# A change to a kernel

A Trainium2 kernel in raw Bass. Each change is traced through the code before it is run; then its result is given, and at the end why.

## The inputs

From the reference program:

~~~python
kernel_name = 'mk_seq_postln_d1_jaxref_r8_b17c87'
_drawn_inputs = setup_inputs
def setup_inputs(seed: int=0):
    np.random.seed(seed)
    _w = jnp.asarray
    def _L0_attn_setup():
        import jax, jax.numpy as jnp
        import numpy as np
        B, N, D = (8, 128, 512)
        H = 8
        HEAD_DIM = D // H
        E = HEAD_DIM // H
        key = jax.random.key(seed)
        ks = jax.random.split(key, 7)
        s = 0.02
        return {'x': jax.random.normal(ks[0], (B, N, D), dtype=jnp.float32), 'Wqk_w': jax.random.normal(ks[1], (2 * HEAD_DIM, D), dtype=jnp.float32) * s, 'Wqk_b': jnp.zeros((2 * HEAD_DIM,), dtype=jnp.float32), 'Wv_w': jax.random.normal(ks[2], (HEAD_DIM, D), dtype=jnp.float32) * s, 'Wv_b': jnp.zeros((HEAD_DIM,), dtype=jnp.float32), 'Wo_w': jax.random.normal(ks[3], (D, HEAD_DIM), dtype=jnp.float32) * s, 'Wo_b': jnp.zeros((D,), dtype=jnp.float32)}
    _L0_attn_in = _L0_attn_setup()
    def _L0_ffn_setup():
        import jax, jax.numpy as jnp
        import numpy as np
        H = 512
        I = 1792
        G = 128
        def dequant(q, s, g=G):
            O, In = q.shape
            return (q.reshape(O, In // g, g).astype(s.dtype) * s[:, :, None]).reshape(O, In)
        key = jax.random.key(seed)
        ks = jax.random.split(key, 7)
        x = jax.random.normal(ks[0], (2, 256, H), dtype=jnp.float32)
        def mk_qlinear(kq, ksc, out_d, in_d):
            q = jax.random.randint(kq, (out_d, in_d), -8, 8, dtype=jnp.int32)
            s = jax.random.uniform(ksc, (out_d, in_d // G), dtype=jnp.float32, minval=0.005, maxval=0.02)
            return (q, s)
        gate_q, gate_s = mk_qlinear(ks[1], ks[2], I, H)
        up_q, up_s = mk_qlinear(ks[3], ks[4], I, H)
        down_q, down_s = mk_qlinear(ks[5], ks[6], H, I)
        return {'x': x, 'gate_q': gate_q, 'gate_s': gate_s, 'up_q': up_q, 'up_s': up_s, 'down_q': down_q, 'down_s': down_s}
    _L0_ffn_in = _L0_ffn_setup()
    _d = {'L0_attn_x': _L0_attn_in['x'], 'L0_attn_Wqk_w': _L0_attn_in['Wqk_w'], 'L0_attn_Wqk_b': _L0_attn_in['Wqk_b'], 'L0_attn_Wv_w': _L0_attn_in['Wv_w'], 'L0_attn_Wv_b': _L0_attn_in['Wv_b'], 'L0_attn_Wo_w': _L0_attn_in['Wo_w'], 'L0_attn_Wo_b': _L0_attn_in['Wo_b'], 'L0_ffn_gate_q': _L0_ffn_in['gate_q'], 'L0_ffn_gate_s': _L0_ffn_in['gate_s'], 'L0_ffn_up_q': _L0_ffn_in['up_q'], 'L0_ffn_up_s': _L0_ffn_in['up_s'], 'L0_ffn_down_q': _L0_ffn_in['down_q'], 'L0_ffn_down_s': _L0_ffn_in['down_s']}
    _x0 = _d['L0_attn_x']
    _d['L0_attn_x'] = jax.random.normal(jax.random.fold_in(jax.random.key(seed), 1), (2, 1024, 512), dtype=_x0.dtype)
    del _x0
    return _d
def setup_inputs(seed=0):
    import zlib
    import numpy as np
    out = dict(_drawn_inputs(seed))
    spreads = {'L0_attn_Wqk_b': (0.0, 0.8), 'L0_attn_Wv_b': (0.0, 0.8), 'L0_attn_Wo_b': (0.0, 0.1)}
    factors = {'L0_attn_Wqk_w': 8.0, 'L0_attn_Wv_w': 8.0, 'L0_attn_Wo_w': 8.0}
    for name, (base, spread) in spreads.items():
        noise = np.random.default_rng([zlib.crc32(name.encode()), seed]).standard_normal(out[name].shape)
        drawn = base * np.exp(spread * noise) if base else spread * noise
        out[name] = jnp.asarray(drawn.astype(out[name].dtype))
    for name, factor in factors.items():
        out[name] = (out[name] * factor).astype(out[name].dtype)
    return out
~~~

## The kernel

This version passes the check below. Parts that the changes do not touch are left out, as marked.

~~~python
from contextlib import ExitStack
import numpy as np
import concourse.bass as bass
from concourse import mybir
ALU = mybir.AluOpType
# ... lines 6 to 12 stand in the diff
T = B * N
H, E = 8, 8
HD = H * E
I = 1792
C = D // P
G = I // P
TB = 512
# ... lines 20 to 28 stand in the diff
STEPS = NG * KT
ALL = NB * STEPS
FG = HG * BT * 2
FIRST = NB * NG * FG
AHEAD = FG + 14
TILES = NB * G
LAG = 3
NM = 6
# ... lines 37 to 43 stand in the diff
        def sb(name, shape, dt):
# ... lines 45 to 64 stand in the diff
        pbuf = sb("pbuf", [P, 4, 2 * TB], F32)
        sg = [pbuf[:, 0, k * TB:(k + 1) * TB] for k in range(2)]
        x32 = sb("x32", [P, C, D], F32)
        wqk_s = sb("wqk_s", [P, C, 2 * HD], F32)
        wv_s = sb("wv_s", [P, C, HD], F32)
# ... lines 70 to 79 left out
        ident = sb("ident", [P, P], F32)
        mhalf = sb("mhalf", [P, BT], F32)
        warm = sb("warm", [P, 1], F32)
        avt = sb("avt", [P, 2, TB], F32)
        att = sb("att", [P, BT, KR], F32)
        attT = sb("attT", [KR, TB], F32)
        rec = sb("rec", [P, BT, HG], F32)
# ... lines 87 to 93 stand in the diff
        rstd = sb("rstd", [P, BT], F32)
        ps = ctx.enter_context(nc.psum_tensor("ps", [P, 8, TB], F32))
        bank = [ps[:, k, :] for k in range(8)]
        AVB = 6
        gbank, ubank = (bank[4], bank[7]), (bank[5], bank[6])
        RING = (4, 5, 7)
        s_xt = [[sem(f"xt_loaded{k}_{c}") for c in range(C)] for k in range(2)]
        s_wqk = sem("qk_weights_loaded")
        s_bqk = sem("qk_bias_loaded")
        s_wv = sem("v_weights_loaded")
        s_wo = sem("out_weights_loaded")
        s_x = [sem(f"x_loaded{b}") for b in range(B)]
        s_gu = sem("gate_up_loaded")
# ... lines 107 to 124 stand in the diff
        s_msp = sem("maxima_split")
        s_mrow = sem("max_parts_ready")
        s_mld = [sem(f"max_rows_in_stack{g}") for g in range(NG)]
        s_scf = sem("scores_full")
        s_exp = sem("exp_done")
# ... lines 130 to 153 left out
        block = ctx.enter_context(nc.Block())
        def ring_at(n):
            first = [("first", AHEAD + 4 * n + j, 0) for j in range(4) if AHEAD + 4 * n + j < FIRST]
# ... lines 157 to 173 left out
        before = [("first", n, 0) for n in range(AHEAD)]
# ... lines 175 to 181 left out
        def ring_bank(*use):
            i = ring_index[use]
            return bank[RING[i % 3] if i < BEFORE_TAIL else (i - BEFORE_TAIL) % C]
# ... lines 185 to 189 left out
        for i, use in enumerate(ring_order):
            read_counts.append(1 + sum(reader(other) == reader(use) for other in ring_order[:i]))
        def wait_read(engine, *use):
            engine.wait_ge(s_rr[reader(use)], read_counts[ring_index[use]])
# ... lines 194 to 206 stand in the diff
            for p in range(2 * TILES):
                slots[p] = [[("ring", *use) for use in uses] for uses in ring.get(p, [[]] * C)]
                if p < HELD or len(turns) == NB:
                    continue
                if t and t % G == 0 and t // G - 1 not in turns:
# ... lines 212 to 225 left out
        def _(sp):
            def load_xt(b):
                for k in range(2):
                    if b == 0 and k == 0:
                        sp.dma_start(wqk_s[:], wqkT).then_inc(s_wqk, 16)
                    for c in range(C):
                        q0 = (2 * b + k) * TB
                        sp.dma_start(xt[k][:, c, :], xT[c, :, q0:q0 + TB]).then_inc(s_xt[k][c], 16)
                    if b == 0 and k == 0:
                        sp.dma_start(bqk_s[:], bqk).then_inc(s_bqk, 16)
# ... lines 236 to 255 stand in the diff
                sp.wait_ge(s_mrow, f + 1)
# ... lines 257 to 264 stand in the diff
            sp.dma_start(ds_s[:], ds).then_inc(s_sc, 16)
            max_rows(1)
# ... lines 267 to 274 stand in the diff
                max_rows(f)
            for blk in range(NB - 1):
                sp.wait_ge(s_res, BT * (blk + 1))
                sp.dma_start(out[blk * BT:(blk + 1) * BT].rearrange("t p n -> p t n"),
                             x1[:, blk * BT:(blk + 1) * BT, :]).then_inc(s_out, 16)
            for t in range(T // P - BT, T // P):
                sp.wait_ge(s_res, t + 1)
                sp.dma_start(out[t], x1[:, t, :]).then_inc(s_out, 16)
            sp.wait_ge(s_out, 16 * (NB - 1 + BT))
        @block.gpsimd
        def _(pool):
            nc.gpsimd.memset(ident[:], 0.0).then_inc(s_id, 1)
# ... lines 287 to 335 stand in the diff
                nc.gpsimd.tensor_tensor(x1t[u][:, 1, c, :], x32[:, c, :], x1t[u][:, 0, c, :], ALU.subtract)\
                  .then_inc(s_lo, 1)
            def apply(n, done):
                pool.wait_ge(s_rstd, n + 1)
                for t in range(BT):
                    x1_t = x1[:, (n % NB) * BT + t, :]
                    nc.gpsimd.tensor_scalar(x1_t, x1_t, mv[:, t, 0:1], rstd[:, t:t + 1], ALU.subtract, ALU.mult)\
                      .then_inc(done, 1)
            for u in range(NB - 1):
                inverse(u)
# ... lines 346 to 356 stand in the diff
                    pool.wait_ge(s_df[C - 1], t - NM + 1)
                nc.gpsimd.tensor_copy(mparts[:, 0, t % NM, :], sg[t % 2]).then_inc(s_mh, 1)
                pool.wait_ge(s_mh, t + 1)
                nc.gpsimd.tensor_tensor(mparts[:, 1, t % NM, :], sg[t % 2], mparts[:, 0, t % NM, :], ALU.subtract)\
# ... lines 361 to 372 left out
                        inverse(NB + blk)
                        apply(NB + blk, s_res)
            for k in range(BT):
# ... lines 376 to 394 stand in the diff
                    act.wait_ge(s_scf, pi + 1)
# ... lines 396 to 402 stand in the diff
                    act.wait_ge(s_rf, ring_count("avT", f - 2, 0))
                nc.scalar.activation(avt[:, f % 2, :], bank[AVB], ACT.Copy).then_inc(s_ave, 1)
            def x1_high(u, c):
                act.wait_ge(s_rf, ring_count("x1T", u, c))
                if u == 2:
                    act.wait_ge(s_av, 2 * STEPS)
                nc.scalar.activation(x1t[u][:, 0, c, :], ring_bank("x1T", u, c), ACT.Copy).then_inc(s_hi, 1)
                if u:
                    act.wait_ge(s_lo, C * (u - 1) + c + 1)
                nc.scalar.activation(x32[:, c, :], ring_bank("x1T", u, c), ACT.Copy).then_inc(s_rr["act"], 1)
            def att_out(u):
                act.wait_ge(s_rf, ring_count("attT", u, 0))
                nc.scalar.activation(attT[:], ring_bank("attT", u, 0)[0:KR, :], ACT.Copy).then_inc(s_rr["act"], 1)
            def ring_use(kind, u, k):
                if kind == "x1T":
                    x1_high(u, k)
                if kind == "attT":
                    att_out(u)
# ... lines 421 to 428 stand in the diff
                    av_out(n // KT - 1)
                for use in ring_at(n):
                    ring_use(*use)
            av_out(NB * NG - 1)
            act.wait_ge(s_ratio, 2)
            act.wait_ge(s_av, ALL)
# ... lines 435 to 444 left out
            def down_out(t, c):
                blk, i = divmod(t, G)
                act.wait_ge(s_df[c], t + 1)
                if i < G - 1:
                    dst, scl = bank[c], dr[:, c, i:i + 1]
                else:
                    dst, scl = y[:, blk % 2, c, :], ds_s[:, c, i:i + 1]
                    if blk >= 2:
                        act.wait_ge(s_tf, BT * (blk - 1))
                nc.scalar.activation(dst, bank[c], ACT.Copy, scale=scl).then_inc(s_dr[c], 1)
            def slot(p, k):
# ... lines 456 to 460 left out
            for p in range(PERIODS):
# ... lines 462 to 472 left out
                slot(p, 3)
        @block.tensor
        def _(pe):
            def projections(b):
                def qk(k, c):
# ... lines 478 to 483 stand in the diff
                def v(c):
                    for k in range(2):
                        mm = nc.tensor.matmul(bank[2][k * HD:(k + 1) * HD, :], wv_s[:, c, :], xt[k][:, c, :],
                                              start=(c == 0), stop=(c == C - 1))
                    if c == C - 1:
# ... lines 489 to 516 stand in the diff
                    wait_read(pe, *ring_order[i - 3])
                if (kind, u, k) == tail[0]:
                    pe.wait_ge(s_exp, 2 * ALL)
                if i >= BEFORE_TAIL + C:
                    wait_read(pe, *ring_order[i - C])
                dst = ring_bank(kind, u, k)
# ... lines 523 to 525 left out
                if kind == "M":
                    pe.wait_ge(s_mxc, u + 1)
                    mm = nc.tensor.transpose(dst[0:HG * BT, 0:P], mx[:, u % 2, :], ident[:])
                elif kind == "avT":
                    pe.wait_ge(s_ave, u + 1)
                    for t in range(BT):
                        mm = nc.tensor.transpose(dst[:, t * P:(t + 1) * P], avt[:, u % 2, t * P:(t + 1) * P], ident[:])
                elif kind == "attT":
                    wait_read(pe, "avT", NG * u + 1, 0)
                    for t in range(BT):
                        mm = nc.tensor.transpose(dst[0:KR, t * P:(t + 1) * P], att[:, t, :], ident[:])
                elif kind == "wo":
# ... lines 538 to 540 left out
                    mm = nc.tensor.matmul(dst, attT[:, k * P:(k + 1) * P], wo_s[:], start=True, stop=True)
                else:
                    pe.wait_ge(s_x1, BT * (u + 1))
                    for t in range(BT):
                        mm = nc.tensor.transpose(dst[:, t * P:(t + 1) * P], x1[:, u * BT + t, k * P:(k + 1) * P],
                                                 ident[:])
                mm.then_inc(s_rf, 1)
            def scores(n, pair):
                u, s = divmod(n, STEPS)
                g, kt = divmod(s, KT)
# ... lines 551 to 565 stand in the diff
                g, kt = divmod(s, KT)
                b = u * TB // N
                pe.wait_ge(s_exp, 2 * n + 2)
                if n == 0:
                    pe.wait_ge(s_vc, 2 * B)
                if kt == 0 and n:
                    pe.wait_ge(s_ave, n // KT)
                for j in range(HG):
                    mm = nc.tensor.matmul(bank[AVB][j * VC:(j + 1) * VC, :], vst[b][:, kt, g * HG + j, :],
                                          pbuf[:, (2 * n + j // 2) % 4, (j % 2) * TB:(j % 2 + 1) * TB],
                                          start=(kt == 0), stop=(kt == KT - 1))
                mm.then_inc(s_av, 1)
# ... lines 578 to 591 stand in the diff
                late = max(1, len(uses) - (2 if len(uses) >= 4 else 0))
                scores(n, 0)
                for use in uses[0:1]:
                    ring_use(*use)
# ... lines 596 to 603 left out
            def gate(t, c):
# ... lines 605 to 607 left out
                for a in range(2):
                    mm = nc.tensor.matmul(gbank[t % 2], wg[:, c, i * P:(i + 1) * P], x1t[blk][:, a, c, :],
                                          start=(c == 0 and a == 0), stop=(a == 1), skip_group_check=True)
                mm.then_inc(s_gf[t % 2], 1)
            def up(t, c):
# ... lines 613 to 615 left out
                elif t == 1:
                    pe.wait_ge(s_ave, NB * NG)
                for a in range(2):
                    mm = nc.tensor.matmul(ubank[t % 2], wu[:, c, i * P:(i + 1) * P], x1t[blk][:, a, c, :],
                                          start=(c == 0 and a == 0), stop=(a == 1), skip_group_check=True)
                mm.then_inc(s_uf[t % 2], 1)
            def down(t, c):
# ... lines 623 to 625 left out
                if t == 0 and c == 0:
                    pe.wait_ge(s_dq, 32)
# ... lines 628 to 632 left out
                for a in range(2):
                    mm = nc.tensor.matmul(bank[c], wd[:, i, c * P:(c + 1) * P], mparts[:, a, t % NM, :],
                                          start=(i == 0 and a == 0), stop=(a == 1), skip_group_check=True)
                mm.then_inc(s_df[c], 1)
            def turn(blk, k):
                for c in range(C):
                    if k == 0:
                        pe.wait_ge(s_dr[c], G * (blk + 1))
                    mm = nc.tensor.transpose(bank[k][:, c * P:(c + 1) * P], y[:, blk % 2, c, k * P:(k + 1) * P],
                                             ident[:])
                mm.then_inc(s_tf, 1)
            def slot(p, k):
# ... lines 645 to 653 left out
            for p in range(PERIODS):
                if p < TILES and p % G == 0:
                    pe.wait_ge(s_hi, C * (p // G + 1))
                    pe.wait_ge(s_lo, C * (p // G + 1))
# ... lines 658 to 664 left out
        def _(dve):
            nc.vector.memset(mhalf[:], -0.5).then_inc(s_const, 1)
            nc.vector.memset(att[:], 0.0).then_inc(s_zero, 1)
            nc.vector.memset(arena[:, 2:4, :], 0.0).then_inc(s_zero, 1)
            dve.wait_ge(s_zero, 2)
# ... lines 670 to 695 stand in the diff
            def combine(f):
                wait_read(dve, "first", (f + 1) * FG - 1, 0)
                if f >= 2:
                    dve.wait_ge(s_rf, ring_count("M", f - 2, 0))
                nc.vector.tensor_tensor(mx[:, f % 2, :], mxh[:, f % 2, :, 0], mxh[:, f % 2, :, 1], ALU.max)\
                  .then_inc(s_mxc, 1)
# ... lines 702 to 708 stand in the diff
                nc.vector.tensor_tensor(mres[:, 0, :], rows, mp[:, f % 2, 0, :], ALU.subtract).then_inc(s_rr["dve"], 1)
                wait_read(dve, "M", f, 0)
                nc.vector.tensor_copy(mp[:, f % 2, 1, :], mres[:, 0, :]).then_inc(s_msp, 1)
                dve.wait_ge(s_msp, 3 * f + 2)
                nc.vector.tensor_tensor(mres[:, 1, :], mres[:, 0, :], mp[:, f % 2, 1, :], ALU.subtract)\
                  .then_inc(s_msp, 1)
                dve.wait_ge(s_msp, 3 * f + 3)
                nc.vector.tensor_copy(mp[:, f % 2, 2, :], mres[:, 1, :]).then_inc(s_mrow, 1)
            def normalise(f):
                dve.wait_ge(s_rf, ring_count("avT", f, 0))
                g = f % NG
                src = ring_bank("avT", f, 0).rearrange("p (t h v) -> p t h v", t=BT, h=HG)
                nc.vector.reciprocal(rec[:], src[:, :, :, E]).then_inc(s_rec, 1)
                dve.wait_ge(s_rec, f + 1)
                dst = att[:, :, g * HG * E:(g + 1) * HG * E].rearrange("p t (h e) -> p t h e", h=HG)
                nc.vector.tensor_tensor(dst, src[:, :, :, 0:E], rec[:].unsqueeze(3).to_broadcast([P, BT, HG, E]),
                                        ALU.mult).then_inc(s_rr["dve"], 1)
            def add_attention(u, t):
                dve.wait_ge(s_rf, ring_count("wo", u, t))
                if t == 0:
                    dve.wait_ge(s_x[u * TB // N], 16)
                x1_t = x1[:, u * BT + t, :]
                nc.vector.tensor_tensor(x1_t, ring_bank("wo", u, t), x1_t, ALU.add).then_inc(s_rr["dve"], 1)
# ... lines 732 to 742 left out
            def scale_ratios():
                dve.wait_ge(s_sc, 48)
                nc.vector.tensor_tensor(small[:], scales[:], scales[:], ALU.mult).then_inc(s_raw, 1)
                dve.wait_ge(s_raw, 1)
                nc.vector.tensor_scalar(small[:], small[:], TINY * TINY / 4, TINY, ALU.is_lt, ALU.mult).then_inc(s_raw, 1)
# ... lines 748 to 750 left out
                nc.vector.reciprocal(small[:], scales[:]).then_inc(s_raw, 1)
                dve.wait_ge(s_raw, 4)
                for first, last, n in ((0, 2 * G * C, C), (2 * G * C, 3 * G * C, G)):
                    own, after, to = [tile[:, first:last].rearrange("p (a n) -> p a n", n=n)
# ... lines 755 to 763 stand in the diff
                    if (u + 1) % FG == 0:
                        combine(u // FG)
                elif kind == "M":
                    split_max(u)
                elif kind == "avT":
                    normalise(u)
                elif kind == "wo":
# ... lines 771 to 777 stand in the diff
                    ring_use(*use)
                if n > STEPS and n % STEPS == 8:
                    mean_variance(n // STEPS - 1)
# ... lines 781 to 788 left out
            def product(t):
                dve.wait_ge(s_uf[t % 2], C * (t // 2 + 1))
                dve.wait_ge(s_gs[t % 2], C * (t // 2 + 1))
                nc.vector.scalar_tensor_tensor(out=sg[t % 2], in0=ubank[t % 2], scalar=us_s[:, t % G, C - 1:C],
                                               in1=sg[t % 2], op0=ALU.mult, op1=ALU.mult).then_inc(s_us[t % 2], 1)
            def down_out(t, c):
                blk, i = divmod(t, G)
                dve.wait_ge(s_df[c], t + 1)
                if i < G - 1:
                    dst, scl = bank[c], dr[:, c, i:i + 1]
                else:
                    dst, scl = y[:, blk % 2, c, :], ds_s[:, c, i:i + 1]
                    if blk >= 2:
                        dve.wait_ge(s_tf, BT * (blk - 1))
                nc.vector.tensor_scalar(dst, bank[c], scl, None, ALU.mult).then_inc(s_dr[c], 1)
            def add_result(blk, k):
                n = BT * blk + k
                dve.wait_ge(s_tf, n + 1)
                nc.vector.tensor_tensor(x1[:, n, :], bank[k], x1[:, n, :], ALU.add).then_inc(s_tr, 1)
            def result_stats(blk, k):
                n = BT * blk + k
                dve.wait_ge(s_tr, n + 1)
                nc.vector.bn_stats(st[:, k, :], x1[:, n, :]).then_inc(s_bn, 1)
            def slot(p, k):
# ... lines 813 to 847 left out
            for k in range(BT):
                x1_t = x1[:, (NB - 1) * BT + k, :]
                dve.wait_ge(s_rstd, 2 * NB + k)
                nc.vector.tensor_scalar(x1_t, x1_t, mv[:, k, 0:1], rstd[:, k:k + 1], ALU.subtract, ALU.mult)\
                  .then_inc(s_res, 1)
def kernel(L0_attn_x, L0_attn_Wqk_w, L0_attn_Wqk_b, L0_attn_Wv_w, L0_attn_Wv_b, L0_attn_Wo_w, L0_attn_Wo_b,
           L0_ffn_gate_q, L0_ffn_gate_s, L0_ffn_up_q, L0_ffn_up_s, L0_ffn_down_q, L0_ffn_down_s):
    import concourse.bacc as bacc
# ... lines 856 to 863 stand in the diff
    wo[HD] = np.asarray(L0_attn_Wo_b)
    arrays = {
        "x": x.reshape(T // P, P, D),
        "xT": x.T.reshape(C, P, T),
# ... lines 868 to 887 left out
~~~

## The check

Each version is built for the chip and then run in the instruction-level simulator with its race detector on. The run must end, and the outputs must be finite and agree with the reference within bounds. A version can fail by a data race, a semaphore race, a deadlock, NaN or inf, wrong values, a read of memory that it has not written, or a refusal by the build. The simulator fills memory that was never written with NaN and refuses most reads of bytes that still belong to an earlier tile.

## Change 1, to the kernel above

~~~diff
--- before.py
+++ after.py
@@ -6,7 +6,7 @@
 ACT = mybir.ActivationFunctionType
 F32 = mybir.dt.float32
 F16 = mybir.dt.float16
-BF16 = mybir.dt.bfloat16
+I32 = mybir.dt.int32
 AX = mybir.AxisListType
 P = 128
 B, N, D = 2, 1024, 512
@@ -20,9 +20,11 @@
 NB = T // TB
 BT = TB // P
 KT = N // P
-SLOTS = 12
-KR = SLOTS * E
-MROW = 9 * E
+KR = 96
+TH = H // 2
+ROWS = P // 2
+MROW = 4 * E
+PARTS = 4 * 2 * (1 + N // TB)
 VC = 32
 HG = 4
 NG = H // HG
@@ -37,7 +39,7 @@
 HELD = 6
 TINY = 2.0 ** -62
 EPS = 1e-5
-MINUS_ONES = float(np.array([0xBF80BF80], np.uint32).view(np.float32)[0])
+MINUS_ONES = float(np.array([0xBC00BC00], np.uint32).view(np.float32)[0])
 def build(nc, x, xT, wqkT, bqk, wvT, bv, woT, gq, gs, uq, us, dq, ds, out):
     ctx = ExitStack()
     with ctx:
@@ -45,20 +47,26 @@
             return ctx.enter_context(nc.sbuf_tensor(name, shape, dt))
         def sem(name):
             return ctx.enter_context(nc.semaphore(name))
-        stack = [sb(f"stack{b}", [P, 2, H * N], BF16) for b in range(B)]
-        ks = [stack[b][0:KR, 0, :].rearrange("p (h n) -> p h n", h=H) for b in range(B)]
-        qs = [stack[b][0:KR, 1, :].rearrange("p (k h n) -> p k h n", k=N // TB, h=H) for b in range(B)]
-        wd = stack[0][:, 0, 0:G * D].bitcast(F16).rearrange("p (g n) -> p g n", g=G)
-        y = stack[0][:, 1, :].bitcast(F32).rearrange("p (b c n) -> p b c n", b=2, c=C)
-        mparts = stack[1][:, 0, 0:2 * NM * TB].bitcast(F16).rearrange("p (s k n) -> p s k n", s=2, k=NM)
+        stack = [sb(f"stack{b}", [P, 2 * TH * N], F16) for b in range(B)]
+        qs = [stack[b][:, 0:TH * N].rearrange("p (k t n) -> p k t n", k=N // TB, t=TH) for b in range(B)]
+        ks = [stack[b][:, TH * N:].rearrange("p (t n) -> p t n", t=TH) for b in range(B)]
+        y = stack[0][:, :].bitcast(F32).rearrange("p (b c n) -> p b c n", b=2, c=C)
+        mparts = stack[1][:, 0:2 * NM * TB].rearrange("p (s k n) -> p s k n", s=2, k=NM)
+        wd = sb("wd", [P, G, D], F16)
+        pick = sb("pick", [P, 2, 2, TH, P], F16)
+        kbias = sb("kbias", [P, 1], F32)
+        onerow = sb("onerow", [1, P], F32)
+        tops = sb("tops", [P, 3], F32)
+        row = sb("row", [1, 8], F32)
+        unit = sb("unit", [P, B], F32)
+        gamma = sb("gamma", [P, B], F32)
         arena = sb("arena", [P, NB, C * TB], F32)
         xt = [arena[:, k, :].rearrange("p (c n) -> p c n", c=C) for k in range(2)]
         vst = [arena[:, 2 + b, :].rearrange("p (k h v) -> p k h v", k=KT, h=H) for b in range(B)]
         x1t = [arena[:, k, :].bitcast(F16).rearrange("p (s c n) -> p s c n", s=2, c=C) for k in range(NB)]
         x1 = sb("x1", [P, T // P, D], F32)
         qkf = x1[:, 8:10, :].rearrange("p a n -> p (a n)")
-        res1 = x1[:, 10:12, :].rearrange("p a n -> p (a n)")
-        part = [x1[:, 12 + i, :].bitcast(BF16) for i in range(3)]
+        high, low = [x1[:, 12 + i, :].bitcast(F16) for i in range(2)]
         vtmp = x1[:, 15, :]
         wg = sb("wg", [P, C, I], F16)
         wu = sb("wu", [P, C, I], F16)
@@ -87,7 +95,7 @@
         mxh = sb("mxh", [P, 2, HG * BT, 2], F32)
         mx = sb("mx", [P, 2, HG * BT], F32)
         mres = sb("mres", [HG * BT, 2, P], F32)
-        mp = sb("mp", [HG * BT, 2, 3, P], BF16)
+        mp = sb("mp", [HG * BT, 2, 3, P], F16)
         st = sb("st", [P, BT, 6], F32)
         mv = sb("mv", [P, BT, 2], F32)
         veps = sb("veps", [P, BT], F32)
@@ -107,18 +115,26 @@
         s_sc = sem("ffn_scales_loaded")
         s_dq = sem("down_q_loaded")
         s_id = sem("identity_ready")
-        s_fill = sem("stack_rows_filled")
+        s_fill = sem("stack1_filled")
+        s_pick = sem("pick_columns_ready")
         s_zero = sem("v_zeroed")
         s_const = sem("constants_set")
         s_proj = sem("projection_full")
         s_projr = sem("projection_read")
         s_vt = sem("v_transposed")
         s_vc = sem("v_placed")
-        s_split = sem("qk_residual_ready")
-        s_parts = sem("qk_parts_ready")
-        s_stk = [sem(f"k_and_q_block0_stacked{b}") for b in range(B)]
-        s_stp = sem("rest_stacked0")
-        s_stq = [sem(f"q_block1_stacked{b}") for b in range(B)]
+        s_top = sem("row_maxima_ready")
+        s_topc = sem("row_maxima_combined")
+        s_turned = sem("row_maxima_turned")
+        s_row = sem("scale_row_steps")
+        s_cast = sem("scales_spread")
+        s_unit = sem("scales_in_place")
+        s_scaled = sem("qk1_scaled")
+        s_high = sem("qk_high_ready")
+        s_low = sem("qk_low_ready")
+        s_put = sem("rows_placed_in_psum")
+        s_kept = sem("rows_kept_in_stack0")
+        s_stk1 = sem("rows_in_stack1")
         s_rf = sem("ring_full")
         s_rr = {"dve": sem("ring_read_by_dve"), "act": sem("ring_read_by_act")}
         s_mxc = sem("maxima_combined")
@@ -194,13 +210,17 @@
         def wait_ring_read(engine, end):
             for name in ("dve", "act"):
                 engine.wait_ge(s_rr[name], sum(reader(use) == name for use in ring_order[:end]))
-        def k_slot(engine, b, i, j, done):
-            r = (3 * i + j) * E
-            engine.dma_start(ks[b][r:r + E, :, :], part[j][HD:2 * HD, :]).then_inc(done, 16)
-        def q_slot(engine, b, i, j, block, done):
-            r = (3 * i + j) * E
-            engine.dma_start(qs[b][r:r + E, block, :, :], part[i][0:HD, block * TB:(block + 1) * TB])\
-                  .then_inc(done, 16)
+        placed = [use for t in range(TH) for use in ((1, 0, t), (0, 0, t), (1, 1, t))] + [(0, 1, t) for t in range(TH)]
+        PUT = (0, 1, AVB)
+        def half_slots(kind, part):
+            return slice(part, part + 3, 2) if kind == 0 else slice(2 * part, 2 * part + 2)
+        def first_unit(n):
+            u, r = divmod(n, H * BT * 2)
+            g, r = divmod(r, FG)
+            tt, r = divmod(r, BT * 4)
+            qt, r = divmod(r, 4)
+            half, jj = divmod(r, 2)
+            return u, g, tt, qt, half, jj
         def slots_of_periods():
             slots, turns, t = {}, {}, 0
             ring = {0: [[tail[0]], [], [tail[1]], []], 1: [[use] for use in tail[2:6]], 5: [[use] for use in tail[6:]]}
@@ -236,20 +256,8 @@
             load_xt(0)
             sp.dma_start(wv_s[:], wvT).then_inc(s_wv, 16)
             sp.dma_start(bv_s[:], bv).then_inc(s_wv, 16)
-            sp.wait_ge(s_fill, 2)
-            for i in range(3):
-                sp.wait_ge(s_parts, i + 1)
-                for j in range(2):
-                    q_slot(sp, 0, i, j, 0, s_stk[0])
-            for j in range(3):
-                sp.wait_ge(s_parts, 3 + j + 1)
-                for i in range(2):
-                    k_slot(sp, 0, i, j, s_stk[0])
             sp.wait_ge(s_proj, 3)
             load_xt(1)
-            for i in range(3):
-                for j in range(3):
-                    q_slot(sp, 0, i, j, 1, s_stq[0])
             sp.dma_start(wo_s[:], woT).then_inc(s_wo, 16)
             def max_rows(f):
                 u, g = divmod(f, NG)
@@ -257,8 +265,10 @@
                 sp.wait_ge(s_rf, ring_count("first", (f + 1) * FG - 1, 0))
                 b, k = divmod(u, N // TB)
                 for i in range(3):
-                    dst = qs[b][MROW + i:MROW + i + 1, k, g * HG:(g + 1) * HG, :]
-                    sp.dma_start(dst, mp[:, f % 2, i, :]).then_inc(s_mld[g], 16)
+                    for jj in range(2):
+                        r = ROWS * jj + MROW + i
+                        sp.dma_start(qs[b][r:r + 1, k, 2 * g:2 * g + 2, :],
+                                     mp[2 * BT * jj:2 * BT * (jj + 1), f % 2, i, :]).then_inc(s_mld[g], 16)
             max_rows(0)
             sp.dma_start(gs_s[:], gs).then_inc(s_sc, 16)
             sp.dma_start(us_s[:], us).then_inc(s_sc, 16)
@@ -267,8 +277,7 @@
             sp.dma_start(x1[:, 0:8, :], x[0:8].rearrange("t p n -> p t n")).then_inc(s_x[0], 16)
             max_rows(2)
             max_rows(3)
-            sp.wait_ge(s_stk[1], 16 * 18)
-            sp.wait_ge(s_stq[1], 16 * 9)
+            sp.wait_ge(s_stk1, 16 * PARTS)
             sp.wait_ge(s_vt, B)
             sp.dma_start(x1[:, 8:16, :], x[8:16].rearrange("t p n -> p t n")).then_inc(s_x[1], 16)
             for f in range(4, NB * NG):
@@ -287,49 +296,59 @@
             pool.wait_ge(s_id, 1)
             nc.gpsimd.affine_select(out=ident[:], in_=ident[:], compare_op=ALU.not_equal, fill=1.0, base=0,
                                     pattern=[[-1, P]], channel_multiplier=1).then_inc(s_id, 1)
+            nc.gpsimd.memset(kbias[:], 0.0).then_inc(s_fill, 1)
+            nc.gpsimd.memset(onerow[:], 1.0).then_inc(s_pick, 1)
+            nc.gpsimd.memset(pick[:].bitcast(F32), 0.0).then_inc(s_pick, 1)
+            pool.wait_ge(s_fill, 1)
+            pool.wait_ge(s_pick, 2)
             pool.wait_ge(s_id, 2)
-            def fill(b):
-                for k, value in enumerate((MINUS_ONES, 0.0)):
-                    if 2 * b + k:
-                        pool.wait_ge(s_fill, 2 * b + k)
-                    nc.gpsimd.memset(stack[b][64:96, k, :].bitcast(F32), value).then_inc(s_fill, 1)
-            fill(0)
+            for kind in range(2):
+                for part in range(2):
+                    for t in range(TH):
+                        own = pick[:, kind, part, t, :].rearrange("p (j s e) -> p j s e", j=2, e=E)
+                        src = ident[:, kind * HD:(kind + 1) * HD].rearrange("p (j e t) -> p j e t", j=2, t=TH)
+                        nc.gpsimd.tensor_copy(own[:, :, half_slots(kind, part), :],
+                                              src[:, :, :, t].unsqueeze(2).to_broadcast([P, 2, 2, E])).then_inc(s_pick, 1)
+            pool.wait_ge(s_pick, 18)
+            for jj in range(2):
+                r = ROWS * jj + MROW
+                nc.gpsimd.memset(kbias[r:r + 3, :], -1.0).then_inc(s_fill, 1)
+            pool.wait_ge(s_fill, 3)
+            nc.gpsimd.memset(stack[1][:].bitcast(F32), 0.0).then_inc(s_fill, 1)
+            pool.wait_ge(s_fill, 4)
+            for jj in range(2):
+                r = ROWS * jj + MROW
+                nc.gpsimd.memset(stack[1][r:r + 3, TH * N:].bitcast(F32), MINUS_ONES).then_inc(s_fill, 1)
             def inverse(n, tiles=slice(0, BT)):
                 pool.wait_ge(s_st, n + 1)
                 nc.gpsimd.tensor_scalar(veps[:, tiles], mv[:, tiles, 1], EPS, None, ALU.add).then_inc(s_ve, 1)
                 pool.wait_ge(s_ve, n + 1)
                 nc.gpsimd.tensor_tensor(rstd[:, tiles], veps[:, tiles], mhalf[:, tiles], ALU.pow).then_inc(s_rstd, 1)
-            pool.wait_ge(s_fill, 2)
-            for i in range(3):
-                pool.wait_ge(s_parts, i + 1)
-                q_slot(pool, 0, i, 2, 0, s_stp)
-            for j in range(3):
-                pool.wait_ge(s_parts, 3 + j + 1)
-                k_slot(pool, 0, 2, j, s_stp)
-            pool.wait_ge(s_stk[0], 16 * 12)
-            pool.wait_ge(s_stp, 16 * 6)
+            for c in range(C):
+                pool.wait_ge(s_xt[1][c], 32)
             for c in range(C):
                 pool.dma_start(wg[:, c, :], gq[c]).then_inc(s_gu, 16)
                 pool.dma_start(wu[:, c, :], uq[c]).then_inc(s_gu, 16)
-            fill(1)
-            pool.wait_ge(s_fill, 4)
-            pool.wait_ge(s_projr, 5)
-            pool.wait_ge(s_stq[0], 16 * 9)
-            nc.gpsimd.tensor_copy(part[0], qkf).then_inc(s_parts, 1)
-            pool.wait_ge(s_parts, 7)
-            nc.gpsimd.tensor_tensor(res1, qkf, part[0], ALU.subtract).then_inc(s_split, 1)
-            pool.wait_ge(s_split, 3)
-            nc.gpsimd.tensor_copy(part[1], res1).then_inc(s_parts, 1)
-            pool.wait_ge(s_parts, 8)
-            nc.gpsimd.tensor_tensor(part[2], res1, part[1], ALU.subtract).then_inc(s_parts, 1)
-            pool.wait_ge(s_parts, 9)
-            for i in range(3):
-                for j in range(3):
-                    k_slot(pool, 1, i, j, s_stk[1])
-                    q_slot(pool, 1, i, j, 0, s_stk[1])
-            for i in range(3):
-                for j in range(3):
-                    q_slot(pool, 1, i, j, 1, s_stq[1])
+            pool.wait_ge(s_high, 4)
+            pool.wait_ge(s_fill, 6)
+            pool.wait_ge(s_put, len(placed))
+            nc.gpsimd.tensor_tensor(low, qkf, high, ALU.subtract).then_inc(s_low, 1)
+            pool.wait_ge(s_low, 3)
+            for kind in range(2):
+                for part in range(2):
+                    for slot in range(4)[half_slots(kind, part)]:
+                        for jj in range(2):
+                            r, at = ROWS * jj + E * slot, kind * HD + jj * HD // 2
+                            src = (high, low)[part][at:at + HD // 2, :]
+                            if kind:
+                                pool.dma_start(ks[1][r:r + E, :, :], src).then_inc(s_stk1, 16)
+                                continue
+                            for k in range(N // TB):
+                                pool.dma_start(qs[1][r:r + E, k, :, :], src[:, k * TB:(k + 1) * TB])\
+                                    .then_inc(s_stk1, 16)
+            for g in range(0, G, G // 2):
+                pool.dma_start(wd[:, g:g + G // 2, :], dq[g:g + G // 2].rearrange("g p n -> p g n"))\
+                    .then_inc(s_dq, 16)
             def x1_low(u, c):
                 pool.wait_ge(s_hi, u * C + c + 1)
                 wait_read(pool, "x1T", u, c)
@@ -346,11 +365,6 @@
                 apply(u, s_x1)
                 for c in range(C):
                     x1_low(u, c)
-                if u == 0:
-                    pool.wait_ge(s_scf, 2 * ALL // B)
-                    for g in range(0, G, G // 2):
-                        pool.dma_start(wd[:, g:g + G // 2, :], dq[g:g + G // 2].rearrange("g p n -> p g n"))\
-                            .then_inc(s_dq, 16)
             def inner_parts(t):
                 pool.wait_ge(s_us[t % 2], C * (t // 2 + 1))
                 if t >= NM:
@@ -376,19 +390,42 @@
                 inverse(2 * NB - 1 + k, slice(k, k + 1))
         @block.scalar
         def _(act):
-            def project(b):
+            def project_qk(b):
                 for k in range(2):
                     act.wait_ge(s_proj, 3 * b + k + 1)
                     if b and k == 0:
-                        act.wait_ge(s_parts, 6)
+                        act.wait_ge(s_low, 2)
                     nc.scalar.activation(qkf[:, k * TB:(k + 1) * TB], bank[k], ACT.Identity, bias=bqk_s[:])\
                       .then_inc(s_projr, 1)
+            def project_v(b):
                 act.wait_ge(s_proj, 3 * b + 3)
                 if b:
                     act.wait_ge(s_vt, b)
                 else:
                     act.wait_ge(s_wv, 32)
                 nc.scalar.activation(vtmp, bank[2], ACT.Identity, bias=bv_s[:]).then_inc(s_projr, 1)
+            def high_parts(b):
+                act.wait_ge(s_unit, 3 * b + 3)
+                if b:
+                    act.wait_ge(s_put, len(placed))
+                for k in range(2):
+                    cols = slice(k * TB, (k + 1) * TB)
+                    if b:
+                        nc.scalar.activation(qkf[:, cols], qkf[:, cols], ACT.Copy, scale=unit[:, b:b + 1])\
+                          .then_inc(s_scaled, 1)
+                        act.wait_ge(s_scaled, k + 1)
+                        nc.scalar.activation(high[:, cols], qkf[:, cols], ACT.Copy).then_inc(s_high, 1)
+                    else:
+                        nc.scalar.activation(high[:, cols], qkf[:, cols], ACT.Copy, scale=unit[:, b:b + 1])\
+                          .then_inc(s_high, 1)
+            def keep(n):
+                kind, k, t = placed[n]
+                act.wait_ge(s_put, n + 1)
+                if kind:
+                    nc.scalar.activation(ks[0][:, t, k * TB:(k + 1) * TB], bank[PUT[n % 3]], ACT.Identity,
+                                         bias=kbias[:]).then_inc(s_kept, 1)
+                else:
+                    nc.scalar.activation(qs[0][:, k, t, :], bank[PUT[n % 3]], ACT.Copy).then_inc(s_kept, 1)
             def exps(n):
                 for pair in range(2):
                     pi = 2 * n + pair
@@ -396,7 +433,8 @@
                     if n >= 2:
                         act.wait_ge(s_av, n - 1)
                     nc.scalar.activation(pbuf[:, pi % 4, :].rearrange("p (a n) -> p a n", a=2),
-                                         ps[:, 2 * (pi % 2):2 * (pi % 2) + 2, :], ACT.Exp).then_inc(s_exp, 1)
+                                         ps[:, 2 * (pi % 2):2 * (pi % 2) + 2, :], ACT.Exp,
+                                         scale=gamma[:, n // (ALL // B):n // (ALL // B) + 1]).then_inc(s_exp, 1)
             def av_out(f):
                 act.wait_ge(s_av, (f + 1) * KT)
                 if f >= 2:
@@ -421,8 +459,17 @@
             act.wait_ge(s_const, 1)
             nc.scalar.activation(warm[:], mhalf[:, 0:1], ACT.Identity)
             act.wait_ge(s_bqk, 16)
-            project(0)
-            project(1)
+            project_qk(0)
+            high_parts(0)
+            act.wait_ge(s_fill, 3)
+            for n in range(3):
+                keep(n)
+            project_v(0)
+            for n in range(3, len(placed)):
+                keep(n)
+            project_qk(1)
+            project_v(1)
+            high_parts(1)
             for n in range(ALL):
                 exps(n)
                 if n and n % KT == 0:
@@ -478,6 +525,7 @@
                     pe.wait_ge(s_xt[k][c], 16 * (b + 1))
                     if b and c == 0:
                         pe.wait_ge(s_projr, 3 * b)
+                        pe.wait_ge(s_kept, len(placed))
                     mm = nc.tensor.matmul(bank[k], wqk_s[:, c, :], xt[k][:, c, :], start=(c == 0), stop=(c == C - 1))
                     if c == C - 1:
                         mm.then_inc(s_proj, 1)
@@ -489,28 +537,48 @@
                         mm.then_inc(s_proj, 1)
                 def vt():
                     pe.wait_ge(s_projr, 3 * (b + 1))
+                    pe.wait_ge(s_unit, 3 * (b + 1))
+                    for t in range(BT):
+                        mm = nc.tensor.transpose(bank[3][:, t * P:(t + 1) * P], vtmp[:, t * P:(t + 1) * P], ident[:])
+                    mm.then_inc(s_vt, 1)
+                def turn_tops():
+                    pe.wait_ge(s_topc, b + 1)
                     if b:
                         pe.wait_ge(s_vc, 2 * b)
                     else:
                         pe.wait_ge(s_id, 2)
-                    for t in range(BT):
-                        mm = nc.tensor.transpose(bank[3][:, t * P:(t + 1) * P], vtmp[:, t * P:(t + 1) * P], ident[:])
-                    mm.then_inc(s_vt, 1)
-                return [(qk, k, c) for k in range(2) for c in range(C)] + [(v, c) for c in range(C)] + [(vt,)]
+                    nc.tensor.transpose(bank[3][0:1, 0:P], tops[:, 2:3], ident[:]).then_inc(s_turned, 1)
+                def cast_scales():
+                    pe.wait_ge(s_row, 5 * (b + 1))
+                    if b == 0:
+                        pe.wait_ge(s_pick, 1)
+                    nc.tensor.matmul(bank[3][:, P:P + 3], onerow[:], row[0:1, 4:7], start=True, stop=True)\
+                      .then_inc(s_cast, 1)
+                return [(qk, k, c) for k in range(2) for c in range(C)] + [(v, 0), (v, 1), (turn_tops,), (v, 2), (v, 3),
+                                                                           (cast_scales,), (vt,)]
+            def put(n):
+                kind, k, t = placed[n]
+                if n == 0:
+                    pe.wait_ge(s_pick, 18)
+                pe.wait_ge(s_high, k + 1)
+                pe.wait_ge(s_low, k + 1)
+                if n >= 3:
+                    pe.wait_ge(s_kept, n - 2)
+                for part in range(2):
+                    mm = nc.tensor.matmul(bank[PUT[n % 3]], pick[:, kind, part, t, :],
+                                          (high, low)[part][:, k * TB:(k + 1) * TB], start=(part == 0), stop=(part == 1))
+                mm.then_inc(s_put, 1)
             def first_pass(n):
-                u, r = divmod(n, H * BT * 2)
-                h, r = divmod(r, BT * 2)
-                qt, half = divmod(r, 2)
+                u, g, tt, qt, half, jj = first_unit(n)
                 b, k = divmod(u, N // TB)
-                if n == 0:
-                    pe.wait_ge(s_stk[0], 16 * 12)
-                    pe.wait_ge(s_stp, 16 * 6)
-                elif n % (4 * FG) == 0:
-                    pe.wait_ge(s_stk[b], 16 * 18)
-                elif n % (2 * FG) == 0:
-                    pe.wait_ge(s_stq[b], 16 * 9)
-                nc.tensor.matmul(ring_bank("first", n, 0), qs[b][:, k, h, qt * P:(qt + 1) * P],
-                                 ks[b][:, h, half * TB:(half + 1) * TB], start=True, stop=True).then_inc(s_rf, 1)
+                t = 2 * g + tt
+                if b == 0 and qt == 0 and jj == 0:
+                    pe.wait_ge(s_kept, 3 * t + 2 + half if k == 0 else 3 * TH + t + 1)
+                elif n == 2 * H * BT * 2:
+                    pe.wait_ge(s_stk1, 16 * PARTS)
+                rows = slice(ROWS * jj, ROWS * (jj + 1))
+                nc.tensor.matmul(ring_bank("first", n, 0), qs[b][rows, k, t, qt * P:(qt + 1) * P],
+                                 ks[b][rows, t, half * TB:(half + 1) * TB], start=True, stop=True).then_inc(s_rf, 1)
             def ring_use(kind, u, k):
                 i = ring_index[kind, u, k]
                 if 3 <= i < BEFORE_TAIL:
@@ -551,15 +619,15 @@
                 b, k = divmod(u, N // TB)
                 pi = 2 * n + pair
                 if kt == 0 and pair == 0:
-                    pe.wait_ge(s_mld[g], 16 * 3 * (u + 1))
+                    pe.wait_ge(s_mld[g], 16 * 6 * (u + 1))
                 if pi >= 2:
                     pe.wait_ge(s_exp, pi - 1)
                 elif pi == 0:
                     pe.wait_ge(s_vc, 2 * B)
                 for j in range(2):
-                    h = g * HG + 2 * pair + j
-                    mm = nc.tensor.matmul(bank[2 * (pi % 2) + j], ks[b][:, h, kt * P:(kt + 1) * P],
-                                          qs[b][:, k, h, :], start=True, stop=True)
+                    rows, t = slice(ROWS * j, ROWS * (j + 1)), 2 * g + pair
+                    mm = nc.tensor.matmul(bank[2 * (pi % 2) + j], ks[b][rows, t, kt * P:(kt + 1) * P],
+                                          qs[b][rows, k, t, :], start=True, stop=True)
                 mm.then_inc(s_scf, 1)
             def av(n):
                 u, s = divmod(n, STEPS)
@@ -578,14 +646,20 @@
             def piece(p):
                 p[0](*p[1:])
             pe.wait_ge(s_wqk, 16)
-            for n, p in enumerate(projections(0)):
+            pieces = projections(0)
+            turn_v = pieces.pop()
+            for n, p in enumerate(pieces):
                 if n == 2 * C:
                     pe.wait_ge(s_wv, 32)
                 piece(p)
-            later = projections(1)
+            for n in range(3):
+                put(n)
+            later = [(put, n) for n in range(3, 6)] + [turn_v] + [(put, n) for n in range(6, len(placed))]
+            closely = len(later)
+            later += projections(1)
             for n, use in enumerate(before):
                 ring_use(*use)
-                if n >= 8 and n % 2 and later:
+                if later and (n < closely or n % 2):
                     piece(later.pop(0))
             for n in range(ALL):
                 uses = ring_at(n)
@@ -670,26 +744,47 @@
             nc.vector.memset(att[:, :, HD:HD + 1], 1.0)
             for b in range(B):
                 nc.vector.memset(vst[b][:, :, :, E:E + 1], float(HD) ** 0.5)
-            def split(k):
-                cols = slice(k * TB, (k + 1) * TB)
-                dve.wait_ge(s_projr, k + 1)
-                nc.vector.tensor_copy(part[0][:, cols], qkf[:, cols]).then_inc(s_parts, 1)
-                dve.wait_ge(s_parts, 3 * k + 1)
-                nc.vector.tensor_tensor(res1[:, cols], qkf[:, cols], part[0][:, cols], ALU.subtract)\
-                  .then_inc(s_split, 1)
-                dve.wait_ge(s_split, k + 1)
-                nc.vector.tensor_copy(part[1][:, cols], res1[:, cols]).then_inc(s_parts, 1)
-                dve.wait_ge(s_parts, 3 * k + 2)
-                nc.vector.tensor_tensor(part[2][:, cols], res1[:, cols], part[1][:, cols], ALU.subtract)\
-                  .then_inc(s_parts, 1)
+            def row_maxima(b):
+                for k in range(2):
+                    dve.wait_ge(s_projr, 3 * b + k + 1)
+                    nc.vector.tensor_reduce(tops[:, k:k + 1], qkf[:, k * TB:(k + 1) * TB], AX.X, ALU.max,
+                                            apply_absolute_value=True).then_inc(s_top, 1)
+                dve.wait_ge(s_top, 2 * b + 2)
+                nc.vector.tensor_tensor(tops[:, 2:3], tops[:, 0:1], tops[:, 1:2], ALU.max).then_inc(s_topc, 1)
+            def scale_row(b):
+                dve.wait_ge(s_turned, b + 1)
+                src = bank[3][0:1, 0:P].rearrange("p (a n) -> p a n", a=2)
+                nc.vector.tensor_reduce(row[:, 0:2], src, AX.X, ALU.max).then_inc(s_row, 1)
+                dve.wait_ge(s_row, 5 * b + 1)
+                nc.vector.tensor_scalar(row[:, 0:2], row[:, 0:2], 2.0 ** -100, 1.0 / 32, ALU.max, ALU.mult)\
+                  .then_inc(s_row, 1)
+                dve.wait_ge(s_row, 5 * b + 2)
+                bits = row[:, :].bitcast(I32)
+                nc.vector.tensor_scalar(bits[:, 2:4], bits[:, 0:2], 0x7F800000, None, ALU.bitwise_and).then_inc(s_row, 1)
+                dve.wait_ge(s_row, 5 * b + 3)
+                nc.vector.reciprocal(row[:, 4:6], row[:, 2:4]).then_inc(s_row, 1)
+                nc.vector.tensor_tensor(row[:, 6:7], row[:, 2:3], row[:, 3:4], ALU.mult).then_inc(s_row, 1)
+            def place_scales(b):
+                dve.wait_ge(s_cast, b + 1)
+                for kind in range(2):
+                    own = slice(kind * HD, (kind + 1) * HD)
+                    nc.vector.tensor_copy(unit[own, b:b + 1], bank[3][own, P + kind:P + kind + 1]).then_inc(s_unit, 1)
+                nc.vector.tensor_copy(gamma[:, b:b + 1], bank[3][:, P + 2:P + 3]).then_inc(s_unit, 1)
+            def low_parts():
+                dve.wait_ge(s_unit, 3)
+                for k in range(2):
+                    cols = slice(k * TB, (k + 1) * TB)
+                    dve.wait_ge(s_high, k + 1)
+                    nc.vector.scalar_tensor_tensor(out=low[:, cols], in0=qkf[:, cols], scalar=unit[:, 0:1],
+                                                   in1=high[:, cols], op0=ALU.mult, op1=ALU.subtract).then_inc(s_low, 1)
             def place_v(b):
                 dve.wait_ge(s_vt, b + 1)
                 for k in range(2):
                     src = bank[3].rearrange("p (t k h e) -> p t k h e", t=BT, k=2, h=H)[:, :, k, :, :]
                     nc.vector.tensor_copy(vst[b][:, k * BT:(k + 1) * BT, :, 0:E], src).then_inc(s_vc, 1)
             def reduce(n):
-                f, r = divmod(n, HG * BT * 2)
-                qh, half = divmod(r, 2)
+                u, g, tt, qt, half, jj = first_unit(n)
+                f, qh = NG * u + g, (2 * jj + tt) * BT + qt
                 dve.wait_ge(s_rf, ring_count("first", n, 0))
                 nc.vector.tensor_reduce(mxh[:, f % 2, qh, half:half + 1], ring_bank("first", n, 0), AX.X, ALU.max)\
                   .then_inc(s_rr["dve"], 1)
@@ -702,7 +797,7 @@
             def split_max(f):
                 dve.wait_ge(s_rf, ring_count("M", f, 0))
                 if f >= 2:
-                    dve.wait_ge(s_mld[f % NG], 16 * 3 * (f // NG))
+                    dve.wait_ge(s_mld[f % NG], 16 * 6 * (f // NG))
                 rows = ring_bank("M", f, 0)[0:HG * BT, 0:P]
                 nc.vector.tensor_copy(mp[:, f % 2, 0, :], rows).then_inc(s_msp, 1)
                 dve.wait_ge(s_msp, 3 * f + 1)
@@ -755,9 +850,10 @@
                                       for tile in (scales, small, ratio)]
                     nc.vector.tensor_tensor(to[:, :, 0:n - 1], own[:, :, 0:n - 1], after[:, :, 1:n], ALU.mult)\
                       .then_inc(s_ratio, 1)
-            split(0)
-            split(1)
-            place_v(0)
+            row_maxima(0)
+            scale_row(0)
+            place_scales(0)
+            low_parts()
             def ring_use(kind, u, k):
                 if kind == "first":
                     reduce(u)
@@ -771,7 +867,15 @@
                     add_attention(u, k)
             for n, use in enumerate(before):
                 ring_use(*use)
-                if n == AHEAD - 2:
+                if n == 7:
+                    place_v(0)
+                if n == 32:
+                    row_maxima(1)
+                if n == 38:
+                    scale_row(1)
+                if n == 43:
+                    place_scales(1)
+                if n == AHEAD - 1:
                     place_v(1)
             for n in range(ALL):
                 for use in ring_at(n):
@@ -856,8 +960,8 @@
     from concourse.bass_utils import run_bass_kernel_spmd
     x = np.asarray(L0_attn_x).reshape(T, D)
     wqk, bqk = np.asarray(L0_attn_Wqk_w), np.asarray(L0_attn_Wqk_b)
-    wqk = wqk.reshape(H, E, 2, D).transpose(2, 1, 0, 3).reshape(2 * HD, D)
-    bqk = bqk.reshape(H, E, 2).transpose(2, 1, 0).reshape(2 * HD, 1)
+    wqk = wqk.reshape(TH, 2, E, 2, D).transpose(3, 1, 2, 0, 4).reshape(2 * HD, D)
+    bqk = bqk.reshape(TH, 2, E, 2).transpose(3, 1, 2, 0).reshape(2 * HD, 1)
     bv = np.asarray(L0_attn_Wv_b)
     wo = np.zeros((KR, D), np.float32)
     wo[0:HD] = np.asarray(L0_attn_Wo_w).T
~~~

### Trace

1. Hunks in order.
- Constants: `BF16` goes and `I32` comes; `KR = 96`, `TH = 4`, `ROWS = 64`, `MROW = 32`, `PARTS = 24`; `MINUS_ONES` becomes two fp16 words.
- Buffers: the stacks shrink, `wd` gets its own tensor, and `pick`, `kbias`, `onerow`, `tops`, `row`, `unit`, `gamma` are new. `high` and `low` lie in x1 blocks 12 and 13. `mp` is F16.
- Semaphores: split, parts and stack semaphores give way to top, row, cast, unit, high, low, put, kept and stk1.
- Helpers: `placed`, `PUT = (0, 1, 6)`, `half_slots`, `first_unit`.
- SP: stacking DMAs go; `max_rows` issues six DMAs; the x load waits on `s_stk1`.
- Pool: builds `pick`, `kbias` and the stack1 fill, computes the second `low`, issues 24 stacking DMAs, loads `wd` early.
- ACT: `high_parts`, `keep`, exp with `scale=gamma`.
- PE: `turn_tops`, `cast_scales`, `put`, row-tiled passes, a new piece schedule.
- DVE: maxima, scales, `low_parts`, new reduce index and placement.
- Host: a new q/k row order.

2. Space. The old stacks took 2 x 32 KiB and the new ones take 2 x 16 KiB. `wd` adds 14,336 bytes, `pick` 4,096, and the rest is under 1 KiB. The total falls. `y` needs 2·4·512 fp32 = 16 KiB, exactly stack0. `mparts` needs 6144 of 8192 fp16 elements.

3. Row layout. The host gives row `kind*64 + jj*32 + e*4 + t` for head `2t+jj`. `pick` reads ident columns as (j e t) and writes columns `j*64 + slot*8 + e`. The rearrange gives s = 8, and slots 0 to 3 are used. For q, high is in slots 0,2 and low in 1,3; for k, high is in 0,1 and low in 2,3. The four products hi·hi, lo·hi, hi·lo, lo·lo each occur once. Batch 1's DMAs take 32 source partitions (e,t) into 8 rows x 4 t, the same order.

4. Are the DMA counts right? q: 4 slots x 2 jj x 2 blocks = 16; k: 4 x 2 = 8; total 24 = `PARTS`. `max_rows`: 3 x 2 = 6 per f, and both waits use `16 * 6`. The source `mp[8jj:8jj+8]` is ordered (tt, qt), since reduce writes `qh = (2*jj + tt)*BT + qt`, at most 15 in a 16-wide tile. The destination is t = 2g, 2g+1 by 512. It closes.

5. Numeric range. `row[0:2]` is max/32; masking leaves a power of two s, so scaled values lie below 64. A product sum is below 8·64·64 = 32768, under fp16's largest value, so the three-part fp16 maximum is finite. `row[6]` is s_q·s_k, and exp multiplies by it after the subtraction. Rows 32 to 34 hold -1 in ks: `kbias` for stack0, 0xBC00 for stack1. The maxima fill the same rows of qs, and rows 35 to 63 are zero. High plus low carries about 22 bits. The bitwise immediate 0x7F800000 is exact even as an fp32 number; the Trainium skill says an immediate is a raw pattern in raw-bit mode. How the builder encodes it is not visible, so a small risk remains.

6. Bank 3 life. `turn_tops` writes columns 0:128. `scale_row` reads them after `s_turned`, and `cast_scales` waits `s_row >= 5(b+1)`; the increments are reduce, scale, and, reciprocal, mult = 5. `place_scales` reads columns 128:131, and `vt` waits `s_unit >= 3(b+1)`. For b=1 `turn_tops` waits `s_vc >= 2`, so `place_v(0)` has read. The first scores wait `s_vc >= 2B`. No pair is unordered.

7. Startup chain. PE finishes proj 1,2, v(0), v(1), then `turn_tops` needs `s_topc` 1, which needs `s_projr` 2. Next come v(2), v(3), cast, and put(0..2), which need `s_high` and `s_low` up to 2, produced after `s_unit` 3. ACT runs keep(0..2), then `project_v(0)`, for which `s_proj` is 3 already. `first_pass(0)` needs kept 2 and half 1 needs kept 3; both are among the three puts issued. No cycle.

8. Interleaving. After ring uses 0,1,2 come put 3,4,5; after 3 comes `vt`; after 4..13 come put 6..15. DVE's `place_v(0)` at n=7 needs that `vt`, already issued. put(n) waits `s_kept >= n-2`, which frees its bank. Ring use 16 is t=1 and needs kept 5. At k=1, `3*TH + t + 1` is the position of (0,1,t) plus one: 13 for t=0, 16 for t=3.

9. Could batch 1 deadlock? Its 15 pieces go after odd uses 15 to 43. The second qk ends at 29; DVE does `row_maxima(1)` after use 32. PE's turn at 35 needs only reads through 32 in order to get there. DVE's `scale_row(1)` follows use 38, while PE reaches cast at 41 after waiting for read 38. `place_scales(1)` follows use 43, as PE's `vt` does. `place_v(1)` follows use 45. Lines 175 to 181 may insert an M use; both engines enumerate the same `before`, so the offsets agree.

10. qkf, high and low reuse. ACT rewrites qkf for b=1 after `s_low >= 2`, and `row_maxima(0)` precedes that through `s_unit`. `high_parts(1)` waits `s_unit` 6 and `s_put` 16, so maxima and puts have read. It scales in place and waits `s_scaled` before reading. Pool waits `s_high` 4, `s_put` 16 and `s_fill` 6 (1+2+1+2 memsets). Its own `s_low` increment comes after both DVE ones, so no earlier wait can be met by it. The x load over blocks 8 to 15 waits all 24 DMAs and both `s_vt`.

11. Is `s_pick >= 1` met by the wrong memset? `onerow` is issued first on Pool. The Trainium skill describes that queue as strict FIFO, but warns that consecutive Pool instructions are not a barrier between cores. Here the reader is PE, behind a completion semaphore. `pick` itself is used only at 18 = 2 + 16.

12. Row tiles. Heads jj=0 and 1 use partitions 0:64 and 64:128. The Trainium skill warns that different row tiles writing one PSUM bank collide. Scores send j to banks 2(pi%2)+j, and reuse waits on `s_exp`. Consecutive first-pass uses rotate over 4, 5, 7, and the third-next waits for its read. Banks 0, 1 and 6 of `put` are released by `s_kept` 16 before qk(1), and bank 6 by ACT order before `s_exp` 2.

13. Stack overwrites. `max_rows` writes qs only after `s_rf` covers the group's first passes, themselves after `s_kept` or `s_stk1`. `mparts` now crosses stack1's q and k regions, but its writes follow gate/up work that PE issues after all scores; the tail waits `s_exp >= 2*ALL`. `wd` no longer overlaps ks, so dropping its `s_scf` wait is harmless. `gamma` for both batches is ready, since ACT waited `s_unit` 6.

14. Operands. Small memsets start at partitions 32 and 96, and unit copies at 0 and 64. The `pick` memset has four free dimensions, all contiguous. `low_parts` inputs share quadrants.

15. Weighing. No fault was found. The riskiest new access is the row-tiled first pass reading stack0 just after ACT's copies, closed by `pe.wait_ge(s_kept, 3 * t + 2 + half if k == 0 else 3 * TH + t + 1)`. What remains is builder behaviour on the bitwise immediate. The forecast is a pass.

Verdict before the run: it passes the check (chance of passing: 83 in 100).

### Result

The version passed the check. It also gave the right result on a Trainium2 chip.

## Why change 1 passed

A near version failed with a data race:

~~~text
RaceCondition: Serialization hazard (Pool instruction with Q7 core 2 writing SBUF partitions 32-47 then Pool instruction with Q7 core 0 writing SBUF partitions 32-47): the earlier instruction is Pool instruction #26 and engine Pool is only synchronized with Pool instructions through #10 when the current instruction issues; two Q7 cores both reading, or both writing, the same 16 SBUF partitions at the same time can corrupt data and hang the Pool engine (seen on trn2 hardware). Make the Pool engine wait for the earlier instruction's completion before it issues the current one.
Earlier instruction:
[cut]
~~~

From that version to this one:

~~~diff
--- before.py
+++ after.py
@@ -310,7 +310,9 @@
                         nc.gpsimd.tensor_copy(own[:, :, half_slots(kind, part), :],
                                               src[:, :, :, t].unsqueeze(2).to_broadcast([P, 2, 2, E])).then_inc(s_pick, 1)
+            pool.wait_ge(s_pick, 18)
             for jj in range(2):
                 r = ROWS * jj + MROW
                 nc.gpsimd.memset(kbias[r:r + 3, :], -1.0).then_inc(s_fill, 1)
+            pool.wait_ge(s_fill, 3)
             nc.gpsimd.memset(stack[1][:].bitcast(F32), 0.0).then_inc(s_fill, 1)
             pool.wait_ge(s_fill, 4)
@@ -329,8 +331,8 @@
                 pool.dma_start(wu[:, c, :], uq[c]).then_inc(s_gu, 16)
             pool.wait_ge(s_high, 4)
+            pool.wait_ge(s_fill, 6)
             pool.wait_ge(s_put, len(placed))
             nc.gpsimd.tensor_tensor(low, qkf, high, ALU.subtract).then_inc(s_low, 1)
             pool.wait_ge(s_low, 3)
-            pool.wait_ge(s_fill, 6)
             for kind in range(2):
                 for part in range(2):
~~~

The change could most easily have broken where Pool moves from operands starting at partition 0 to memsets starting at 32 and 96. The rule comes from the message: two Q7 cores must not both write, or both read, the same 16 partitions at once, so Pool must wait for its own earlier instruction. Cores are counted from the operand's start partition.

The `pick` copies start at 0, so core 2 writes partitions 32-47. The next memset, `kbias[r:r + 3, :]` with r = 32, gives 32-47 to core 0. That matches the message's order, core 2 then core 0. The message names no tensor, so #26 is likely the last of the 16 `pick` copies. The different destination tensors do not matter, only the partitions. `pool.wait_ge(s_pick, 18)` (2 memsets + 16 copies) now orders the pair.

Two similar crossings are closed in the same diff. `pool.wait_ge(s_fill, 3)` stands between the `kbias` memsets and the full `stack[1]` memset. `pool.wait_ge(s_fill, 6)` now precedes the `low` subtraction instead of following it, so the memsets at 32 and 96 are complete first. The near run stopped at its first report; these two without their waits were not run separately.

The trace in hindsight. The forecast was right, but no step names the crossing that the near version failed on. Step 11 cites the Pool core warning, then considers only PE as reader. Step 10 counts `s_fill` 6 correctly (1+2+1+2) and step 14 notes starts at 32 and 96, without joining either to the core map. Step 15 ranks the row-tiled `s_kept` read as riskiest; its count does hold. Step 9 on the M use and step 13 on gate/up order rest partly on left-out lines. The pass settles step 5's doubt about the bitwise immediate, in the simulator and, by the correct chip result, there too.

To carry over. When a change adds Pool compute instructions whose operands start at different partitions, work out from each start which core touches which 16 partitions, and require a completion wait between neighbours that give the same partitions to different cores, even on unrelated tensors.
